# A change to a kernel

A Trainium2 kernel in raw Bass. Each change is traced through the code before it is run; then its result is given, and at the end why.

## The inputs

The reference program's inputs, by name, type and shape:

~~~text
L0_attn_inputs_embeds: float32 [16, 256, 128]
L0_attn_Wqkv: float32 [12, 384, 128]
L0_attn_bqkv: float32 [12, 384]
L0_attn_Wproj: float32 [12, 128, 128]
L0_attn_bproj: float32 [12, 128]
L0_ffn_k0: bool [256, 512]
L0_ffn_k1: bool [512, 512]
L0_ffn_k2: bool [512, 128]
L0_ffn_s0: float32 []
L0_ffn_s1: float32 []
L0_ffn_s2: float32 []
L1_attn_A_log: float32 [128, 16]
L1_attn_B_p: float32 [128, 16]
L1_attn_C_p: float32 [128, 16]
L1_attn_D_p: float32 [128]
L1_attn_W_dt: float32 [128, 128]
L1_attn_b_dt: float32 [128]
L1_ffn_w_gate: float32 [352, 128]
L1_ffn_w_up: float32 [352, 128]
L1_ffn_w_down: float32 [128, 352]
L2_attn_Wq: float32 [128, 128]
L2_attn_Wk: float32 [128, 128]
L2_attn_Wv: float32 [128, 128]
L2_attn_Wo: float32 [128, 128]
L2_ffn_Wq: float32 [128, 512]
L2_ffn_Wk: float32 [128, 512]
L2_ffn_Wv: float32 [128, 512]
L2_ffn_Wqa: float32 [128, 64]
L2_ffn_Wqb: float32 [64, 512]
L2_ffn_Wka: float32 [128, 64]
L2_ffn_Wkb: float32 [64, 512]
L2_ffn_Wg1a: float32 [128, 16]
L2_ffn_Wg1b: float32 [16, 512]
L2_ffn_bg1: float32 [512]
L2_ffn_Wg2a: float32 [128, 16]
L2_ffn_Wg2b: float32 [16, 512]
L2_ffn_bg2: float32 [512]
L2_ffn_We: float32 [128, 4]
L2_ffn_Wga: float32 [128, 64]
L2_ffn_Wgb: float32 [64, 512]
L2_ffn_norm_w: float32 [64]
L2_ffn_Wo: float32 [512, 128]
L3_attn_Wq: float32 [128, 128]
L3_attn_Wk: float32 [128, 128]
L3_attn_Wv: float32 [128, 128]
L3_attn_Wo: float32 [128, 128]
L3_attn_W_down_kv: float32 [128, 32]
L3_attn_W_up_k: float32 [32, 128]
L3_attn_W_up_v: float32 [32, 128]
L3_ffn_gate_w: float32 [16, 128]
L3_ffn_expert_bias: float32 [16]
L3_ffn_w1: float32 [16, 64, 128]
L3_ffn_b1: float32 [16, 64]
L3_ffn_w2: float32 [16, 128, 64]
L3_ffn_b2: float32 [16, 128]
L3_ffn_w3: float32 [16, 64, 128]
L3_ffn_b3: float32 [16, 64]
L3_ffn_sw1: float32 [128, 128]
L3_ffn_sb1: float32 [128]
L3_ffn_sw2: float32 [128, 128]
L3_ffn_sb2: float32 [128]
L3_ffn_sw3: float32 [128, 128]
L3_ffn_sb3: float32 [128]
~~~

## The kernel

This version passes the check below. Parts that the changes do not touch are left out, as marked.

~~~python
import concourse.bass as bass
from concourse import mybir
from contextlib import ExitStack
FP32 = mybir.dt.float32
BF16 = mybir.dt.bfloat16
ALU = mybir.AluOpType
ACT = mybir.ActivationFunctionType
AX = mybir.AxisListType
P = 128
B, T, C = 16, 256, 128
NT = B * T // P
LN_EPS = 1e-5
LAYERS = 4
ROW = 100
ONE = 24
class Chain:
    def __init__(self, engine, sem, per=0):
        self.engine, self.sem, self.per, self.n = engine, sem, per, 0
# ... lines 19 to 25 left out
def build(nc, d, out):
# ... lines 27 to 30 left out
    row = [[top.enter_context(nc.semaphore(f"row{p}_{k}")) for k in range(max(SEMS[p::2]))] for p in range(2)]
    stage = [0]
    taken = []
    def first_sem(name):
        return top.enter_context(nc.semaphore("first_" + name))
# ... lines 36 to 46 left out
    def next_stage():
        assert len(taken) == SEMS[stage[0]], (stage[0], len(taken))
        stage[0] += 1
        taken.clear()
    def ready_next(sp):
        n = stage[0] + 1
        used = row[n % 2][:SEMS[n]]
        nc.sync.sem_clear(range(used[0].num, used[-1].num + 1))
        for s in used:
            sp.sem_inc(s, ONE)
    def pipeline(eng, stages, lags, count=B):
        peel = lags + lags % 2
        for n in range(peel):
            for lag, stage in stages:
                if n >= lag:
                    stage(n - lag, (n - lag) % 2)
        with eng.Fori(peel // 2, count // 2) as i:
            for p in range(2):
                for lag, stage in stages:
                    stage(i * 2 + (p - lag), (p - lag) % 2)
        for n in range(count, count + lags):
# ... lines 68 to 73 stand in the diff
    x = sb(top, "x_res", [P, NT, C])
    xn = sb(top, "xn", [P, NT, C])
    xn_T = sb(top, "xn_T", [P, B * T])
    s_tok = sb(top, "s_tok", [P, NT, C])
    eye = sb(top, "eye", [P, P])
    win, we, cmask = sb(top, "a_win", [P, 4, P]), sb(top, "a_we", [P, 4]), sb(top, "a_cmask", [P, 384])
    rank, eb = sb(top, "rank", [P, 16]), sb(top, "r_eb", [P, 16])
    NL = 12
    W_Q, W_K, W_V, W_P, W_QN = (slice(128 * k, 128 * k + 128) for k in range(5))
    B_Q, B_V, B_P, B_K = 640, 641, 642, 643
    WCOLS = 644
    NS_ = 16
    def state_space(m):
        own = ExitStack()
        next_stage()
        NU, U, S = 4, 1024, 4
        W = T + 1
        cols, A, wdt, diag = (m[n] for n in ("cols", "A", "wdt", "diag"))
        dt = sb(own, "m_dt", [P, 2, U])
        du = sb(own, "m_du", [P, 2, S, W])
# ... lines 94 to 100 left out
        with nc.Block() as block:
            @block.sync
            def _(sp):
                ready_next(sp)
            @block.gpsimd
            def _(pool):
                nc.gpsimd.memset(a[:].rearrange("p k b t -> p (k b) t")[:, :, 0], 0.0)
                nc.gpsimd.memset(du[:].rearrange("p k b t -> p (k b) t")[:, :, 0], 0.0).then_inc(s_pad, 1)
            @block.tensor
            def _(pe):
                def step(n):
                    if n >= 1:
                        pe.wait_ge(s_dte, ONE + n)
                    for k in range(2):
                        mm = nc.tensor.matmul(ps[:, k], wdt[:], xn_T[:, U * n + 512 * k:U * n + 512 * k + 512], start=True, stop=True)
                    mm.then_inc(s_dtp, 1)
                step(0)
                for r, (n, m) in enumerate(items):
                    y = ps[:, 4 + 2 * (n % 2):6 + 2 * (n % 2)].rearrange("p b (t c) -> p (b t) c", t=4)
                    if m == 0 and n >= 2:
                        pe.wait_ge(s_yt, ONE + n - 1)
                    if m == 2 and n + 1 < NU:
                        step(n + 1)
                    pe.wait_ge(s_g, ONE + r + 1)
                    for t in range(8):
                        b, h = t // 2, P * (t % 2)
                        mm = nc.tensor.matmul(y[:, t], g[:, r % NH, b, 1 + h:1 + h + P], diag[:, m], start=(m == 0 and t % 4 == 0), stop=False)
                    mm.then_inc(s_y, 1)
                    if m == NS_ - 1:
                        for t in range(8):
                            mm = nc.tensor.matmul(y[:, t], xn_T[:, U * n + P * t:U * n + P * t + P], diag[:, NS_], start=False, stop=(t % 4 == 3))
                        mm.then_inc(s_unit, 1)
            @block.scalar
            def _(act):
# ... lines 135 to 164 left out
            def _(dve):
                def clip(n):
                    dve.wait_ge(s_dte, ONE + n + 1)
                    nc.vector.tensor_scalar(dt[:, n % 2], dt[:, n % 2], 0.001, 0.02, ALU.max, ALU.min).then_inc(s_dt, 1)
                def rise(n):
                    u = xn_T[:, U * n:U * n + U].rearrange("p (b t) -> p b t", b=S)
                    nc.vector.tensor_tensor(du[:, n % 2, :, 2:W], u[:, :, 1:T], u[:, :, 0:T - 1], ALU.subtract).then_inc(s_du, 1)
                rise(0)
                clip(0)
                for r, (n, m) in enumerate(items):
                    if m == 0:
                        dve.wait_ge(s_du0, ONE + n + 1)
                        dve.wait_ge(s_du, ONE + n + 1)
                    dve.wait_ge(s_at, ONE + r + 1)
                    if r >= NH:
                        dve.wait_ge(s_y, ONE + r - NH + 1)
                    nc.vector.tensor_tensor_scan(g[:, r % NH].rearrange("p b t -> p (b t)"), du[:, n % 2].rearrange("p b t -> p (b t)"),
                                                 a[:, r % NA].rearrange("p b t -> p (b t)"), 0.0, ALU.add, ALU.mult).then_inc(s_g, 1)
                    if m == 9 and n + 1 < NU:
                        clip(n + 1)
                        rise(n + 1)
# ... lines 186 to 193 left out
    def first_layer(xqT, wgu_T, wd_T, m):
# ... lines 195 to 232 left out
        s_x, s_eye = [first_sem(f"x{c}") for c in range(NCH)], first_sem("eye")
# ... lines 234 to 237 left out
        nc.sync.dma_start(eye[:], d["eye"]).then_inc(s_eye, 16)
# ... lines 239 to 243 left out
        s_pn, s_an, s_mean, s_turn, s_xt, s_xc, s_gram, s_S = (sem("g_" + n) for n in ("pn", "an", "mean", "turn", "xt", "xc", "gram", "S"))
# ... lines 245 to 265 left out
        before = {s: uses[n - BANKS] for n, s in enumerate(uses) if n >= BANKS}
# ... lines 267 to 284 left out
        with nc.Block() as block:
            @block.sync
            def _(sp):
# ... lines 288 to 320 left out
            def _(pe):
# ... lines 322 to 330 left out
                def turn(c):
                    if c >= 2:
                        pe.wait_ge(s_xt, ONE + c - 1)
                    for k in range(4):
                        mm = nc.tensor.transpose(ps[:, 2 + c % 2, P * k:P * k + P], xn[:, 4 * c + k], eye[:])
# ... lines 336 to 434 left out
                def back(u):
# ... lines 436 to 438 left out
                    for k in range(4):
                        mm = nc.tensor.transpose(ps[:, 4 * (u % 2) + 3, P * k:P * k + P], prod[:, P * k:P * k + P], eye[:])
                    mm.then_inc(s_tr, 1)
                def normal_T(u, at):
                    pe.wait_ge(d_n, ONE + u + 1)
                    for k in range(4):
                        mm = nc.tensor.transpose(ps[:, at, P * k:P * k + P], xn[:, 4 * u + k], eye[:])
                    mm.then_inc(s_lt, 1)
                def weights_T(at):
                    pe.wait_ge(g_wq, ONE + 1)
                    for k in range(9):
                        mm = nc.tensor.transpose(ps[:, at + k // 3, P * (k % 3):P * (k % 3) + P], wq[:, P * k:P * k + P], eye[:])
                    mm.then_inc(s_wT, 1)
                def quant_T(u, at):
                    pe.wait_ge(g_xq, ONE + u + 1)
                    for k in range(4):
                        mm = nc.tensor.transpose(ps[:, at, P * k:P * k + P], unit[:, u % 2, P * k:P * k + P], eye[:])
# ... lines 456 to 471 left out
                        b = 2 * u + k
                        nc.tensor.matmul(ps[:, mine + 1, 256 + k:257 + k], Pm[:, b], means[:, 0, b:b + 1], start=True, stop=True)
                        mm = nc.tensor.matmul(ps[:, mine + 2, 256 * k:256 * k + 256], Pm[:, b],
                                              xn_T[:, T * b:T * b + T], start=True, stop=True)
                    mm.then_inc(s_s, 1)
                    if u >= 1:
                        normal_T(u - 1, mine + 3)
                    if u == 1:
                        pe.wait_ge(d_r1, ONE + 4 * u + 3)
                        weights_T(other)
                    if u >= 2:
                        pe.wait_ge(d_r1, ONE + 4 * u + 1)
                        quant_T(u - 2, other)
                    for k in range(4):
                        for q, done in enumerate((a_hi1, a_mid1, g_lo1)):
                            pe.wait_ge(done, ONE + 4 * u + k + 1)
                            mm = nc.tensor.matmul(ps[:, mine], w2[:, k], PARTS1[:, q, k], start=(q == 0 and k == 0), stop=(q == 2 and k == 3))
                    mm.then_inc(s_g, 1)
                for u in range(NCH):
                    hidden0(u)
# ... lines 492 to 500 stand in the diff
                def moments(c, ks):
                    if ks[0] == 0:
                        dve.wait_ge(s_x[c], 16)
                    for k in ks:
                        nc.vector.bn_stats(st[:, 4 * c + k], x[:, 4 * c + k]).then_inc(s_bn, 1)
                def aggregate(c):
                    dve.wait_ge(s_bn, ONE + 4 * c + 4)
                    for k in range(4):
                        ins = nc.vector.bn_aggr(mv[:, 4 * c + k], st[:, 4 * c + k])
                    ins.then_inc(s_ag, 1)
                def shift(c):
                    dve.wait_ge(s_rs, ONE + c + 1)
                    k = slice(4 * c, 4 * c + 4)
                    nc.vector.scalar_tensor_tensor(out=nm[:, k], in0=mv[:, k, 0], scalar=-1.0, in1=rs[:, k],
                                                   op0=ALU.mult, op1=ALU.mult).then_inc(s_nm, 1)
                def centre(c):
                    dve.wait_ge(s_mean, ONE + c + 1)
                    if c >= 2:
                        dve.wait_ge(s_gram, ONE + c - 1)
                    mean = ps[:, c % 2, 0:2 * C].rearrange("p (b c) -> p b c", b=2)[:, :, None, :].broadcast_to([P, 2, 2, C])
# ... lines 521 to 544 left out
                def plus_eye(l, g):
                    dve.wait_ge(p_A, ONE + NB * l + g + 1)
                    nc.vector.tensor_tensor(Bm[:, rows(g), :], four(bank(l, "A", g)), eye[:, None, :].broadcast_to([P, G, C]),
# ... lines 548 to 566 left out
                def state_space_parameters(l):
# ... lines 568 to 575 left out
                    elif l == 10:
                        mch.settle()
                        mch.did(nc.vector.tensor_reduce(csum[:, 0:1], coef[:], AX.X, ALU.add))
                        for k in range(NS_ // 2):
                            mch.did(nc.vector.tensor_scalar(diag[:, k], eye[:], coef[:, k:k + 1], None, ALU.mult))
                    elif l == 11:
                        mch.settle()
                        mch.did(nc.vector.tensor_tensor(csum[:, 1:2], cols[:, 1:2], csum[:, 0:1], ALU.subtract))
                        for k in range(NS_ // 2, NS_):
                            mch.did(nc.vector.tensor_scalar(diag[:, k], eye[:], coef[:, k:k + 1], None, ALU.mult))
                        mch.settle()
                        mch.did(nc.vector.tensor_scalar(diag[:, NS_], eye[:], csum[:, 1:2], None, ALU.mult))
# ... lines 588 to 645 left out
                def residual(u):
                    dve.wait_ge(s_tr, ONE + u + 1)
                    xt = x[:, 4 * u:4 * u + 4, :].rearrange("p a c -> p (a c)")
                    nc.vector.tensor_tensor(xt, xt, ps[:, 4 * (u % 2) + 3], ALU.add).then_inc(d_x, 1)
# ... lines 650 to 719 left out
            def _(act):
# ... lines 721 to 837 left out
            def _(pool):
# ... lines 839 to 848 left out
                nc.gpsimd.tensor_copy(state[:, :, 2 * C:3 * C], eye[:, None, :].broadcast_to([P, B, C])).then_inc(s_acc, 1)
# ... lines 850 to 892 left out
    def fp4_ffn(xqT, wgu_T, wd_T, loads):
# ... lines 894 to 905 left out
        s_z, s_gu, s_sg, s_h, s_scale, s_unit, s_step, s_round, s_q = (
            sem("q1_" + n) for n in ("z", "gu", "sg", "h", "scale", "unit", "step", "round", "q"))
        s_T, s_hT, s_dn, s_gs, s_gm, s_x, s_bn, s_ag, s_ln, s_rs, s_nm, s_n, s_xp, s_xt = (
            sem("q1_" + n) for n in ("T", "hT", "dn", "gs", "gm", "x", "bn", "ag", "ln", "rs", "nm", "n", "xp", "xt"))
        s_pre = sem("q1_pre")
        GATE, UP, TURN, DOWN, NORM = 0, 2, 4, 6, 7
        flat = lambda a: a.rearrange("p t f -> p (t f)")
        LAST = 8
        with nc.Block() as block:
            @block.sync
            def _(sp):
                for dst, src in loads:
                    sp.dma_start(dst, src).then_inc(s_pre, 16)
                ready_next(sp)
                sp.wait_ge(s_pre, ONE + 16 * len(loads))
            @block.tensor
            def _(pe):
                def gate_up(n):
                    if n >= 1:
                        pe.wait_ge(s_h, ONE + n)
                    for bank, w in ((GATE, wgu_T[:, 0:F1]), (UP, wgu_T[:, F1:2 * F1])):
# ... lines 927 to 929 left out
                def turn(n):
                    pe.wait_ge(s_q, ONE + n + 1)
                    if n >= 1:
                        pe.wait_ge(s_hT, ONE + n)
                    for t in range(2):
                        for k in range(KC):
                            mm = nc.tensor.transpose(ps[:, TURN + t, P * k:P * k + P], q[:, n % 2, t, P * k:P * k + P], eye[:])
                    mm.then_inc(s_T, 1)
                def down(n):
                    pe.wait_ge(s_hT, ONE + n + 1)
                    if n >= 1:
                        pe.wait_ge(s_gs, ONE + n)
                    for t in range(2):
                        for k in range(KC):
                            mm = nc.tensor.matmul(ps[:, DOWN, C * t:C * t + C], hT[:, n % 2, t, P * k:P * k + P], wd_T[:, k],
                                                  start=(k == 0), stop=(k == KC - 1))
                    mm.then_inc(s_dn, 1)
                def normal_T(m):
                    pe.wait_ge(s_n, ONE + m + 1)
                    if m >= 1:
                        pe.wait_ge(s_xt, ONE + m)
# ... lines 951 to 966 stand in the diff
                def gate(n):
                    act.wait_ge(s_gu, ONE + 2 * n + 1)
                    if n >= 2:
                        act.wait_ge(s_h, ONE + n - 1)
                    nc.scalar.activation(sg[:, n % 2], ps[:, GATE:GATE + 2, 0:F1], ACT.Silu).then_inc(s_sg, 1)
                def turned(n):
                    act.wait_ge(s_T, ONE + n + 1)
                    if n >= 2:
                        act.wait_ge(s_dn, ONE + n - 1)
                    nc.scalar.activation(hT[:, n % 2], ps[:, TURN:TURN + 2, 0:FH], ACT.Copy).then_inc(s_hT, 1)
                def result(n):
                    act.wait_ge(s_dn, ONE + n + 1)
                    if n >= 2:
                        act.wait_ge(s_x, ONE + n - 1)
                    nc.scalar.activation(gs[:, n % 2], ps[:, DOWN, 0:T], ACT.Silu).then_inc(s_gs, 1)
                def deviations(m):
                    k = slice(4 * m, 4 * m + 4)
                    act.wait_ge(s_ag, ONE + m + 1)
                    nc.scalar.activation(rs[:, k], mv[:, k, 1], ACT.Ln, bias=eps[:, 0:1]).then_inc(s_ln, 1)
                    act.wait_ge(s_ln, ONE + m + 1)
# ... lines 987 to 1018 left out
            def _(dve):
                def product(n):
# ... lines 1021 to 1024 left out
                    nc.vector.tensor_tensor(h[:, n % 2], sg[:, n % 2], ps[:, UP:UP + 2, 0:F1], ALU.mult).then_inc(s_h, 1)
                def scales(n):
                    amax, scale, inv = (sc[:, n % 2, k] for k in range(3))
                    dve.wait_ge(s_h, ONE + n + 1)
# ... lines 1029 to 1069 left out
            def _(pool):
                def to_units(n):
                    pool.wait_ge(s_scale, ONE + 4 * n + 4)
                    nc.gpsimd.tensor_tensor(blocks(flat(unit[:, n % 2])), blocks(flat(h[:, n % 2])), spread16(sc[:, n % 2, 2]), ALU.mult).then_inc(s_unit, 1)
                def to_scale(n):
                    pool.wait_ge(s_round, ONE + 2 * n + 2)
                    if n >= 2:
                        pool.wait_ge(s_T, ONE + n - 1)
                    nc.gpsimd.tensor_tensor(q[:, n % 2, :, 0:F1].rearrange("p t (b s) -> p t b s", s=16),
                                            unit[:, n % 2].rearrange("p t (b s) -> p t b s", s=16),
                                            sc[:, n % 2, 1].rearrange("p (t b) -> p t b", t=2)[:, :, :, None].broadcast_to([P, 2, NBK, 16]),
                                            ALU.mult).then_inc(s_q, 1)
                def residual(n):
                    rows = slice(2 * n, 2 * n + 2)
                    g = gs[:, n % 2].rearrange("p (a c) -> p a c", a=2)
                    pool.wait_ge(s_gs, ONE + n + 1)
                    nc.gpsimd.tensor_tensor(g, g, s_tok[:, rows], ALU.mult).then_inc(s_gm, 1)
                    pool.wait_ge(s_gm, ONE + n + 1)
                    nc.gpsimd.tensor_tensor(x[:, rows], x[:, rows], g, ALU.add).then_inc(s_x, 1)
                pool.wait_ge(s_z, ONE + 1)
                for n in range(B + LAST):
                    if 0 <= n - 3 < B:
                        residual(n - 3)
                    if n < B:
                        to_units(n)
                    if 0 <= n - 1 < B:
                        to_scale(n - 1)
# ... lines 1097 to 1120 left out
    def causal_attention(elog, gates, gw, raw, loads):
# ... lines 1122 to 1135 left out
        with nc.Block() as block:
            @block.sync
            def _(sp):
                for dst, src in loads:
                    sp.dma_start(dst, src).then_inc(s_pre, 16)
                ready_next(sp)
                sp.wait_ge(s_pre, ONE + 16 * len(loads))
            @block.tensor
            def _(pe):
# ... lines 1145 to 1159 left out
                def turn(n):
# ... lines 1161 to 1163 left out
                    for k in range(3):
                        mm = nc.tensor.transpose(ps[:, 4 + p, P * k:P * k + P], lg[:, n % 3, P * k:P * k + P], eye[:])
                    mm.then_inc(s_pt, 1)
                def weigh(n):
                    p, v = n % 2, qv[:, n % 4, T:2 * T]
                    pe.wait_ge(s_pte, over(n))
                    pe.wait_ge(s_so, over(n - 2))
                    nc.tensor.matmul(ps[:, 6 + p, 0:C], pT[:, p, T:384], v[:, 0:C], start=True, stop=True)
                    nc.tensor.matmul(ps[:, 6 + p, C:2 * C], pT[:, p, 0:P], v[:, 0:C], start=True, stop=False)
                    nc.tensor.matmul(ps[:, 6 + p, C:2 * C], pT[:, p, P:T], v[:, C:2 * C], start=False, stop=True).then_inc(s_pv, 1)
                nc.tensor.matmul(ps[:, 0, 0:P], win[:, 0], win[:, 1], start=True, stop=True)
                nc.tensor.matmul(ps[:, 0, P:2 * P], win[:, 2], win[:, 3], start=True, stop=True).then_inc(s_fold, 1)
                pe.wait_ge(s_wt, ONE + 1)
                for s in range(B + 3):
                    if 0 <= s - 3 < B:
                        turn(s - 3)
                    if s < B:
                        project(s)
                    if 0 <= s - 1 < B:
                        scores(s - 1)
                    if s == B:
                        pe.wait_ge(s_pre, ONE + 16 * len(loads))
                        pe.wait_ge(s_qe, over(B - 1))
# ... lines 1187 to 1192 stand in the diff
                    act.wait_ge(s_q, over(n))
                    act.wait_ge(s_pv, over(n - 4))
                    nc.scalar.activation(qv[:, n % 4], ps[:, n % 2], ACT.Copy).then_inc(s_qe, 1)
                def exponentials(n):
                    a = lg[:, n % 3]
                    act.wait_ge(s_max, over(n))
                    nc.scalar.activation(a[:, 0:T], a[:, 0:T], ACT.Exp, bias=nm[:, n, 1:2], accum_out=rs[:, n, 1:2])
                    nc.scalar.activation(a[:, T:384], a[:, T:384], ACT.Exp, bias=nm[:, n, 0:1], accum_out=rs[:, n, 0:1]).then_inc(s_exp, 1)
                def take_probs(n):
                    act.wait_ge(s_pt, over(n))
                    act.wait_ge(s_pv, over(n - 2))
                    nc.scalar.activation(pT[:, n % 2], ps[:, 4 + n % 2, 0:384], ACT.Copy).then_inc(s_pte, 1)
                act.wait_ge(s_fold, ONE + 1)
                nc.scalar.activation(wqk[:], ps[:, 0, 0:P], ACT.Copy, scale=float(C) ** -0.5)
                nc.scalar.activation(wvo[:], ps[:, 0, P:2 * P], ACT.Copy).then_inc(s_wt, 1)
                for s in range(B + 3):
                    if 0 <= s - 3 < B:
                        take_probs(s - 3)
                    if s < B:
                        take(s)
                    if 0 <= s - 2 < B:
                        exponentials(s - 2)
                    if s == B + 1:
                        act.wait_ge(s_lora, ONE + 1)
                        nc.scalar.activation(gw["q2"][:], ps[:, 0], ACT.Copy)
                act.wait_ge(s_sub, ONE + 1)
                nc.scalar.activation(ex[:], ex[:], ACT.Exp).then_inc(s_eexp, 1)
            @block.vector
            def _(dve):
# ... lines 1222 to 1260 left out
            def _(pool):
                nc.gpsimd.memset(gates[:, :, :, NE:32], 0.0)
        own.close()
    def gated_linear_attention(gates, gw, loads):
# ... lines 1265 to 1293 left out
        s_yp, s_ys, s_p1, s_x, s_bn, s_bna, s_l1, s_rs, s_xn, s_xp, s_xt = (
            sem("gl_" + n) for n in ("yp", "ys", "p1", "x", "bn", "bna", "l1", "rs", "xn", "xp", "xt"))
        s_zero, s_pre, s_fm, s_lp, s_low = (sem("gl_" + n) for n in ("zero", "pre", "fm", "lp", "low"))
        E_, QK, SC, PR, O_ = 0, (1, 2), (3, 4), (5, 6), 7
# ... lines 1298 to 1300 left out
        between = {2: (("xt", -2, 0),), 5: (("y", -1, 0),), 6: (("v", 1, 0),), 7: (("v", 1, 1),)}
        after = {0: (("z", 1, 0), ("z", 1, 1)),
                 1: (("z", 1, 2), ("z", 1, 3)),
                 2: (("k", 1, 0), ("k", 1, 1)),
                 3: (("mT", 1, 0), ("ms", -1, 1)),
                 4: (("same", 1, 0), ("pp", 1, 0)),
                 5: (("g", 0, 0), ("g", 0, 1)),
                 6: (),
                 7: (("ms", 0, 0), ("low", 2, 0))}
        within = lambda units, b: [(kind, b + ahead, part) for kind, ahead, part in units if 0 <= b + ahead < B]
        slots = [(-2, NJ - 1)] + [(b, j) for b in range(-1, B + 2) for j in range(NJ)]
        turns = [u for b, j in slots for u in within(between.get(j, ()), b) + within(after[j], b)]
        place = {u: n for n, u in enumerate(turns)}
        bank_of = lambda u: PR[place[u] % 2]
        done_by = {"z": (s_z, 4), "k": (s_kx, 2), "mT": (s_mt, 1), "same": (s_sm, 1), "pp": (s_pp, 1), "v": (s_v, 2), "g": (s_g, 2),
                   "ms": (s_mln, 2), "y": (s_ys, 1), "xt": (s_xt, 1), "low": (s_low, 1)}
        with nc.Block() as block:
            @block.sync
            def _(sp):
                for dst, src in loads:
                    sp.dma_start(dst, src).then_inc(s_pre, 16)
                ready_next(sp)
                sp.wait_ge(s_pre, ONE + 16 * len(loads))
            @block.tensor
            def _(pe):
                def emptied(u):
                    n = place[u]
                    if n >= 2:
# ... lines 1329 to 1336 stand in the diff
                    if kind == "low":
                        for i in range(3):
                            for t in range(2):
                                mm = nc.tensor.matmul(bank[64 * t:64 * t + 64, P * i:P * i + P], gw["first"][:, i], tok(t), start=True, stop=True,
                                                      tile_position=(0, 64 * t))
                        mm.then_inc(s_lp, 1)
                    elif kind == "v":
                        if part == 0:
                            mm = nc.tensor.matmul(bank, tok(0), gw["v"][:], start=True, stop=True)
                        else:
                            for half in range(2):
                                at = 64 - 64 * half
                                mm = nc.tensor.matmul(bank[at:at + 64], tok(1)[:, 64 * half:64 * half + 64], gw["v"][:], start=True, stop=True,
                                                      tile_position=(0, at))
                        mm.then_inc(s_vp, 1)
                    elif kind == "mT":
                        for t in range(2):
                            mm = nc.tensor.transpose(bank[0:64, P * t:P * t + P], gates[:, 2 * b + t].rearrange("p k e -> p (k e)"), eye[:])
                        mm.then_inc(s_mtp, 1)
                    elif kind == "ms":
                        pe.wait_ge(s_sq, ONE + 2 * b + part + 1)
                        nc.tensor.matmul(bank, blk[:], sq[:, part], start=True, stop=True).then_inc(s_msp, 1)
                    elif kind == "y":
                        pe.wait_ge(s_on, ONE + 2 * b + 2)
                        for t in range(2):
                            for f in range(NF):
                                mm = nc.tensor.matmul(bank[:, C * t:C * t + C], og[:, f, P * t:P * t + P], wo[:, f], start=(f == 0), stop=(f == NF - 1))
                        mm.then_inc(s_yp, 1)
                    else:
                        pe.wait_ge(s_xn, ONE + b + 1)
                        for t in range(2):
                            mm = nc.tensor.transpose(bank[:, P * t:P * t + P], stg[:, b % 2, t], eye[:])
# ... lines 1369 to 1374 stand in the diff
                    a = low[:, b % 2]
                    if kind in ("z", "k", "g"):
                        pe.wait_ge(s_low, ONE + b + 1)
                    if kind == "z":
                        for t in range(2):
                            R = slice(64 * t + 16 * part, 64 * t + 16 * part + 32)
                            nc.tensor.matmul(banks[t], a[R, 2], gw["zb"][R], start=True, stop=True, tile_position=(R.start, 0)).then_inc(s_zp, 1)
                    elif kind == "k":
                        for t in range(2):
                            R = slice(64 * t, 64 * t + 64)
                            nc.tensor.matmul(banks[t], a[R, 0], gw["kb"][R], start=True, stop=True, tile_position=(R.start, 0)).then_inc(s_kp, 1)
                    elif kind == "g":
                        for f in range(NF):
                            for t in range(2):
                                R = slice(64 * t, 64 * t + 64)
                                mm = nc.tensor.matmul(banks[t][:, P * f:P * f + P], gw["gb"][R, P * f:P * f + P], a[R, 1], start=True, stop=True,
                                                      tile_position=(R.start, 0))
                                if f == NF - 1:
                                    mm.then_inc(s_gp, 1)
                    else:
# ... lines 1395 to 1408 left out
                def decays(J):
# ... lines 1410 to 1419 left out
                    four = ps[:, E_].rearrange("p (r c) -> p r c", r=4)
                    for t in range(2):
                        if kind == 0:
                            mm = nc.tensor.matmul(ps[:, E_, 129 * t:129 * t + 129], gk[:, p, kind, t, F], mids[:, t], start=True, stop=True)
# ... lines 1424 to 1434 left out
                    else:
                        for t in range(2):
                            mm = nc.tensor.transpose(bank[:, T + P * t:T + P * t + P], k2[:, p, t, F], eye[:])
# ... lines 1438 to 1452 left out
                def values(n):
# ... lines 1454 to 1461 left out
                    for t in range(2):
                        for hh in range(2):
                            hc = slice(DK * (2 * f + hh), DK * (2 * f + hh) + DK)
                            mm = nc.tensor.matmul(ps[DK * hh:DK * hh + DK, O_, col + P * t:col + T], v[:, b % 2, t, hc], A[:, hh, T * t:T + P * t],
                                                  start=(t == 0), stop=(t == 1), tile_position=(0, DK * hh))
                    mm.then_inc(s_av, 1)
                for b, j in slots:
# ... lines 1469 to 1471 left out
                    for u in within(between.get(j, ()), b):
# ... lines 1473 to 1486 left out
            def _(act):
                def exps(J):
# ... lines 1489 to 1492 left out
                    if J % 2 == 0:
                        nc.scalar.activation(EX[:, 0, 0:T], ps[:, E_, 1:T + 1], ACT.Exp)
                        nc.scalar.activation(ec[:], ps[:, E_, 0:T + 2:T + 1], ACT.Exp)
                        nc.scalar.activation(EX[:, 0, T:2 * T], ps[:, E_, 1:T + 1], ACT.Exp, scale=-1.0).then_inc(s_ex, 1)
                    else:
                        nc.scalar.activation(two(EX[:, 1])[:, 0:3:2], two(ps[:, E_]), ACT.Exp)
                        nc.scalar.activation(EX[:, 1, T:2 * T], ps[:, E_, 0:T], ACT.Exp, scale=-1.0).then_inc(s_ex, 1)
# ... lines 1500 to 1533 left out
                def square(m):
# ... lines 1535 to 1537 left out
                    nc.scalar.activation(sq[:, m % 2], ps[:, O_], ACT.Square).then_inc(s_sq, 1)
# ... lines 1539 to 1555 left out
                def turned(b):
                    act.wait_ge(s_xp, ONE + b + 1)
                    nc.scalar.activation(xn_T[:, T * b:T * b + T], ps[:, bank_of(("xt", b, 0)), 0:T], ACT.Copy).then_inc(s_xt, 1)
# ... lines 1559 to 1604 left out
            def _(dve):
# ... lines 1606 to 1660 left out
                def gated(m):
# ... lines 1662 to 1666 left out
                    nc.vector.tensor_tensor(og[:, 2 * h:2 * h + 2].rearrange("p f t -> p (f t)"), ps[:, O_],
# ... lines 1668 to 1706 left out
            def _(pool):
# ... lines 1708 to 1774 left out
    def latent_attention(rlog, wl):
# ... lines 1776 to 1796 left out
        with nc.Block() as block:
            @block.sync
            def _(sp):
                ready_next(sp)
            @block.tensor
            def _(pe):
# ... lines 1803 to 1843 left out
                def turn(s, r):
# ... lines 1845 to 1854 left out
                    for k in range(4):
                        g, t = 2 * gp + k // 2, k % 2
                        mm = nc.tensor.transpose(ps[:, 4 + r % 2, P * k:P * k + P], lg[:, s % LG, g, t, P * c:P * c + P], eye[:])
                    mm.then_inc(s_t, 1)
                def weigh(s):
                    b, n = s // 4, s % 4
                    if n == 0:
                        pe.wait_ge(s_v, ONE + b + 1)
                        if b >= 1:
                            pe.wait_ge(s_on, ONE + b)
                    pe.wait_ge(s_ta, ONE + 3 * s + 3)
                    pe.wait_ge(s_td, ONE + s + 1)
                    for c in range(2):
                        for of_sums in range(2):
                            for g in range(4):
                                R = slice(32 * g, 32 * g + 32)
                                wts = ones8[:, n, :] if of_sums else v[:, b % 2, c, P * n + 32 * g:P * n + 32 * g + 32]
                                mm = nc.tensor.matmul(ps[R, 6, T * of_sums:T * of_sums + T], wts, pT[:, s % 2, c, g // 2, T * (g % 2):T * (g % 2) + T],
                                                      start=(n == 0 and c == 0 and not of_sums), stop=(n == 3 and c == 1 and of_sums == 1),
                                                      tile_position=(0, 32 * g))
# ... lines 1875 to 1880 stand in the diff
                    if s < NS:
                        score(s)
                    if 0 <= s - L < NS:
                        turn(s - L, 2)
                        turn(s - L, 3)
                    if 0 <= s - L - 1 < NS:
                        weigh(s - L - 1)
                    if s % 4 == 0 and s // 4 < B:
                        values(s // 4)
                    if s % 4 == 2 and s // 4 + 1 < B:
                        queries_keys(s // 4 + 1)
                    if s % 4 == 1 and s >= 9:
                        project_out((s - 9) // 4)
            @block.scalar
            def _(act):
                act.wait_ge(s_lat, ONE + 1)
                nc.scalar.activation(lat[:], ps[0:32, 0, 0:P], ACT.Copy).then_inc(s_late, 1)
                nc.scalar.activation(wq[:], wq[:], ACT.Copy, scale=float(C) ** -0.5)
                act.wait_ge(s_fold, ONE + 1)
                nc.scalar.activation(wkv[:].rearrange("p a c -> p (a c)"), ps[:, 1, 0:2 * P], ACT.Copy).then_inc(s_wt, 1)
# ... lines 1901 to 1952 left out
            def _(dve):
                def copy(s):
                    dve.wait_ge(s_t, ONE + 4 * s + 2)
                    if s >= 2:
                        dve.wait_ge(s_av, ONE + s - 1)
                    nc.vector.tensor_copy(pT[:, s % 2, 0, 1], ps[:, 5]).then_inc(s_td, 1)
                def clip(s):
                    dve.wait_ge(s_s, ONE + s + 1)
                    if s >= LG:
                        dve.wait_ge(s_t, ONE + 4 * (s - LG + 1))
                    nc.vector.tensor_scalar(lg[:, s % LG].rearrange("p g t k -> p (g t k)"), ps[:, 0:4].rearrange("p g k -> p (g k)"),
                                            -CLAMP, CLAMP, ALU.max, ALU.min).then_inc(s_clip, 1)
                def maximum(s):
                    dve.wait_ge(s_dec, ONE + s + 1)
                    nc.vector.tensor_reduce(nm[:, s % LG], lg[:, s % LG].rearrange("p g t k -> p (g t) k"), AX.X, ALU.max, negate=True).then_inc(s_max, 1)
                def normalise(b):
                    dve.wait_ge(s_ri, ONE + b + 1)
                    if b >= 2:
                        dve.wait_ge(s_wo, ONE + b - 1)
                    nc.vector.tensor_tensor(oT[:, b % 2], ps[:, 6, 0:T], ri[:, b % 2], ALU.mult).then_inc(s_on, 1)
                for s in range(SLOTS):
                    if 0 <= s - L < NS:
                        copy(s - L)
                    if s % 4 == 0 and s >= 8:
                        normalise((s - 8) // 4)
                    if s < NS:
                        clip(s)
                    if 0 <= s - 1 < NS:
                        maximum(s - 1)
            @block.gpsimd
            def _(pool):
                def mask_keys(b):
                    pool.wait_ge(s_q, ONE + b + 1)
                    nc.gpsimd.tensor_tensor(kp[:, b % 2], qT[:, b % 2, 1, None, :].broadcast_to([P, 4, T]),
                                            kmask[:, :, None].broadcast_to([P, 4, T]), ALU.mult).then_inc(s_k, 1)
                for p in range(2):
                    ins = nc.gpsimd.memset(v[:, p], 0.0)
                ins.then_inc(s_zero, 1)
                mask_keys(0)
                for s in range(NS):
                    pool.wait_ge(s_clip, ONE + s + 1)
                    nc.gpsimd.tensor_tensor(lg[:, s % LG].rearrange("p g t k -> p g (t k)"), lg[:, s % LG].rearrange("p g t k -> p g (t k)"),
                                            decay[:].rearrange("p t k -> p (t k)")[:, None, :].broadcast_to([P, 4, 2 * T]), ALU.mult).then_inc(s_dec, 1)
                    if s % 4 == 2 and s // 4 + 1 < B:
                        mask_keys(s // 4 + 1)
        own.close()
    def route(rlog, gates, wts):
        own = ExitStack()
        next_stage()
        top, tmp, den = (sb(own, "r_" + n, [P, NT]) for n in ("top", "tmp", "den"))
        hot, hot2, sg, bi = (sb(own, "r_" + n, [P, NT, NX]) for n in ("hot", "hot2", "sg", "bi"))
        s_ch, s_sig, s_w = (sem("r_" + n) for n in ("ch", "sig", "w"))
        v = rlog.rearrange("p (t e) -> p t e", e=NX)
        b = lambda a: a[:, :, None].broadcast_to([P, NT, NX])
        with nc.Block() as block:
            @block.sync
            def _(sp):
                for n in ("w1", "w3", "w2", "b1", "b3", "b2"):
# ... lines 2011 to 2016 stand in the diff
                nc.gpsimd.memset(gates[:, :, NX], 1.0)
            @block.scalar
            def _(act):
                nc.scalar.activation(sg[:], v, ACT.Sigmoid).then_inc(s_sig, 1)
            @block.vector
            def _(dve):
                ch = Chain(dve, s_ch)
                ch.did(nc.vector.tensor_tensor(bi[:], v, eb[:, None, :].broadcast_to([P, NT, NX]), ALU.add))
                ch.settle()
                first_largest(ch, bi[:], NX, rank, top[:], hot[:], tmp[:])
                ch.did(nc.vector.scalar_tensor_tensor(out=bi[:], in0=hot[:], scalar=-3e38, in1=bi[:], op0=ALU.mult, op1=ALU.add))
                ch.settle()
                first_largest(ch, bi[:], NX, rank, top[:], hot2[:], tmp[:])
                ch.did(nc.vector.tensor_tensor(hot[:], hot[:], hot2[:], ALU.add))
                ch.settle()
                dve.wait_ge(s_sig, ONE + 1)
                ch.did(nc.vector.tensor_tensor(sg[:], sg[:], hot[:], ALU.mult))
                ch.settle()
                ch.did(nc.vector.tensor_reduce(den[:], sg[:], AX.X, ALU.add))
                ch.settle()
                ch.did(nc.vector.tensor_scalar(den[:], den[:], 1e-10, None, ALU.add))
                ch.settle()
                ch.did(nc.vector.reciprocal(den[:], den[:]))
                ch.settle()
                nc.vector.tensor_tensor(gates[:, :, 0:NX], sg[:], b(den), ALU.mult)
        own.close()
    def experts_ffn(gates, wts):
# ... lines 2044 to 2059 left out
        s_gt, s_gte, s_z1, s_z3, s_a, s_m, s_h, s_y, s_g, s_p, s_x, s_out = (
            sem("x_" + n) for n in ("gt", "gte", "z1", "z3", "a", "m", "h", "y", "g", "p", "x", "out"))
        with nc.Block() as block:
            @block.sync
            def _(sp):
                def gate_out(u):
                    sp.wait_ge(s_gte, ONE + u + 1)
                    sp.dma_start(gate_rows.ap()[u], gT[0:NX, u % 2]).then_inc(s_gd[u % 2], 16)
                    sp.wait_ge(s_gd[u % 2], ONE + 16 * (u // 2) + 16)
                def gate_in(u, half, js):
                    return sp.dma_start(gb[64 * half:64 * half + 64, u % 2, js, :],
                                        gate_rows.ap()[u].rearrange("(j h) t -> h j t", h=2)[half, None, js].broadcast_to([64, js.stop - js.start, U]))
                gate_out(0)
                for j in range(NG_):
                    for half in range(2):
                        gate_in(0, half, slice(j, j + 1)).then_inc(s_first[j], 16)
                for u in range(NU):
                    if u + 1 < NU:
                        gate_out(u + 1)
                        if u >= 1:
                            sp.wait_ge(s_m, ONE + NG_ * u)
                        for half in range(2):
                            gate_in(u + 1, half, slice(0, NG_)).then_inc(s_gb[(u + 1) % 2], 16)
                    sp.wait_ge(s_x, ONE + u + 1)
                    sp.dma_start(out.rearrange("(t p) c -> p t c", p=P)[:, 4 * u:4 * u + 4, :], x[:, 4 * u:4 * u + 4, :]).then_inc(s_out, 16)
                sp.wait_ge(s_out, ONE + 16 * NU)
            @block.tensor
            def _(pe):
                def turn_gates(u):
                    if u >= 1:
                        pe.wait_ge(s_gte, ONE + u)
                    for k in range(4):
                        mm = nc.tensor.transpose(ps[:, 7, P * k:P * k + P], gates[:, 4 * u + k, :], eye[:])
                    mm.then_inc(s_gt, 1)
                def hidden(u, j):
# ... lines 2095 to 2099 left out
                    if r >= 2:
                        pe.wait_ge(s_h, ONE + r - 1)
                    nc.tensor.matmul(ps[:, 2 + r % 2], w3[:, j], tok, start=True, stop=True).then_inc(s_z3, 1)
                def down(u):
                    pe.wait_ge(s_h, ONE + (u + 1) * NB)
# ... lines 2105 to 2122 left out
            def _(act):
                def take_gates(u):
                    act.wait_ge(s_gt, ONE + u + 1)
                    if u >= 2:
                        act.wait_ge(s_y, ONE + u - 1)
                        act.wait_ge(s_gd[u % 2], ONE + 16 * (u // 2))
                    nc.scalar.activation(gT[:, u % 2], ps[:, 7], ACT.Copy).then_inc(s_gte, 1)
                def result(u):
                    act.wait_ge(s_y, ONE + u + 1)
                    if u >= 2:
                        act.wait_ge(s_x, ONE + u - 1)
                    nc.scalar.activation(gs[:, u % 2], ps[:, 6], ACT.Silu).then_inc(s_g, 1)
                take_gates(0)
                for u in range(NU):
                    for j in range(NB):
                        r = NB * u + j
                        act.wait_ge(s_z1, ONE + r + 1)
                        if r >= 2:
                            act.wait_ge(s_h, ONE + r - 1)
                        nc.scalar.activation(a1[:, r % 2], ps[:, r % 2], ACT.Silu, bias=b1[:, j:j + 1]).then_inc(s_a, 1)
                        if j == 2 and u >= 1:
                            result(u - 1)
                        if j == 6 and u + 1 < NU:
                            take_gates(u + 1)
                result(NU - 1)
            @block.vector
            def _(dve):
# ... lines 2150 to 2156 left out
                for u in range(NU):
                    for j in range(NB):
# ... lines 2159 to 2172 left out
                        nc.vector.scalar_tensor_tensor(out=h[:, u % 2, j], in0=ps[:, 2 + r % 2], scalar=b3[:, j:j + 1], in1=gated[:, r % 2],
                                                       op0=ALU.add, op1=ALU.mult).then_inc(s_h, 1)
# ... lines 2175 to 2189 left out
def host_layout(v):
# ... lines 2191 to 2193 left out
    d = {"x": f["L0_attn_inputs_embeds"].reshape(B * T, C), "eye": np.eye(P, dtype=np.float32)}
# ... lines 2195 to 2228 left out
    d["g2_blk"] = (np.kron(np.eye(2), np.ones((64, 64))) / 64.0).astype(np.float32)
# ... lines 2230 to 2258 left out
~~~

## The check

Each version is built for the chip and then run in the instruction-level simulator with its race detector on. The run must end, and the outputs must be finite and agree with the reference within bounds. A version can fail by a data race, a semaphore race, a deadlock, NaN or inf, wrong values, a read of memory that it has not written, or a refusal by the build. The simulator fills memory that was never written with NaN and refuses most reads of bytes that still belong to an earlier tile.

## Change 1, to the kernel above

~~~diff
--- before.py
+++ after.py
@@ -68,6 +68,9 @@
             for lag, stage in stages:
                 if n - lag < count:
                     stage(n - lag, (n - lag) % 2)
+    def keep_clock(n, spare):
+        for _ in range(n):
+            nc.tensor.matmul(spare, eye[:], eye[:], start=True, stop=True)
     def pair(name):
         return [sem(name + "_even"), sem(name + "_odd")]
     ps = top.enter_context(nc.psum_tensor("ps", [P, 8, 512], FP32))
@@ -492,9 +495,13 @@
                     if u >= 1:
                         back(u - 1)
                     rest(u)
+                spare = ps[:, 3, 0:P]
+                keep_clock(8, spare)
                 back(NCH - 1)
                 quant_T(NCH - 2, 1)
+                keep_clock(18, spare)
                 normal_T(NCH - 1, 0)
+                keep_clock(30, spare)
                 quant_T(NCH - 1, 2)
             @block.vector
             def _(dve):
@@ -951,16 +958,26 @@
                     for k in range(4):
                         mm = nc.tensor.transpose(ps[:, NORM, P * k:P * k + P], xn[:, 4 * m + k], eye[:])
                     mm.then_inc(s_xp, 1)
+                spare = ps[:, UP, 0:P]
                 pe.wait_ge(s_z, ONE + 1)
                 gate_up(0)
                 for n in range(B + LAST):
+                    ending = n >= B
+                    if n == B:
+                        pe.wait_ge(s_h, ONE + B)
                     if 0 <= n - 2 < B:
+                        if ending:
+                            keep_clock(7, spare)
                         turn(n - 2)
                     if n + 1 < B:
                         gate_up(n + 1)
                     if 0 <= n - 2 < B:
+                        if ending:
+                            keep_clock(7, spare)
                         down(n - 2)
                     if n % 2 == 0 and 0 <= n // 2 - 3 < B // 2:
+                        if n // 2 - 3 >= B // 2 - 2:
+                            keep_clock(16, spare)
                         normal_T(n // 2 - 3)
             @block.scalar
             def _(act):
@@ -1187,6 +1204,7 @@
                         nc.tensor.matmul(ps[:, 0], raw["la"][:], raw["lb"][:], start=True, stop=True).then_inc(s_lora, 1)
                     if 0 <= s - 3 < B:
                         weigh(s - 3)
+                keep_clock(12, ps[:, 4, 0:P])
             @block.scalar
             def _(act):
                 def take(n):
@@ -1329,8 +1347,10 @@
                         kind, b, part = turns[n - 2]
                         s, per = done_by[kind]
                         pe.wait_ge(s, ONE + per * b + part + 1)
+                ends = {("y", B - 1, 0): 16, ("xt", B - 1, 0): 34, ("xt", B - 2, 0): 12}
                 def project(u):
                     kind, b, part = u
+                    keep_clock(ends.get(u, 0), ps[:, E_, 0:P])
                     emptied(u)
                     bank = ps[:, bank_of(u)]
                     tok = lambda t: xn_T[:, T * b + P * t:T * b + P * t + P]
@@ -1369,6 +1389,8 @@
                         mm.then_inc(s_xp, 1)
                 def project_two(u, w):
                     kind, b, part = u
+                    if b == 0 and kind != "g":
+                        keep_clock(8, ps[:, O_, 0:P])
                     emptied(u)
                     emptied(w)
                     banks = [ps[:, bank_of(u)], ps[:, bank_of(w)]]
@@ -1875,6 +1897,7 @@
                     mm.then_inc(s_av, 1)
                 queries_keys(0)
                 for s in range(SLOTS):
+                    keep_clock({0: 16, 1: 4, 2: 14, 3: 10}.get(s, 0), ps[:, 6, 0:P])
                     if 0 <= s - L < NS:
                         turn(s - L, 0)
                         turn(s - L, 1)
@@ -2011,6 +2034,9 @@
                     sp.dma_start(wts[n][:], d["x3_" + n]).then_inc(s_w, 16)
                 ready_next(sp)
                 sp.wait_ge(s_w, ONE + 16 * 6)
+            @block.tensor
+            def _(pe):
+                keep_clock(90, ps[:, 0, 0:P])
             @block.gpsimd
             def _(pool):
                 nc.gpsimd.memset(gates[:, :, NX + 1:P], 0.0)
~~~

### Trace

1. The diff in order.
 - `keep_clock(n, spare)`: n fp32 matmuls `eye` by `eye`, `start=True, stop=True`, no increment, no wait.
 - `first_layer`, PE tail: 8, 18 and 30 of them into bank 3, columns 0:128.
 - `fp4_ffn`, PE: one new wait `s_h >= ONE + B`, fillers into `UP` = bank 2.
 - `causal_attention`, PE end: 12 into bank 4.
 - `gated_linear_attention`: fillers into `E_` = bank 0 near the end, and into `O_` = bank 7 for b = 0.
 - `latent_attention`: fillers into bank 6 at s = 0..3.
 - `route`: a new tensor block, 90 into bank 0.

2. Legality of the helper. Stationary and moving operands are `eye` [128,128] FP32 in SBUF, and the output is 128 fp32 columns of one bank, 512 bytes. The Trainium skill's PSUM page allows one bank per matmul and fp32 output. `eye` is loaded under `s_eye` in the first stage, and every filler there follows PE transposes that already read it. No printed line writes it again. The same page says `start=True` clears the written bits of the whole 2 KiB bank, so an open accumulation group or a pending reader in the chosen bank is what matters below.

3. `first_layer`, bank 3. NCH = 8. `back(u)` writes bank `4 * (u % 2) + 3`: back(6) writes 3, back(7) writes 7. `residual(6)` on DVE reads bank 3 after `s_tr >= ONE + 7`. Can the first 8 fillers meet that read? They follow the u = 7 trip, where back(6) comes before rest(7). The printed part with `normal_T(u - 1, mine + 3)` makes PE wait `d_n >= ONE + 7`, the normalised x of unit 6. That value comes from x after residual(6), so the bank 3 read is finished. It must also lie after back(6), or it could never be met, so it is in rest(7).

4. Another bank 3 use: normal_T(5, 3) at u = 6 is overwritten already by back(6), which the previous code orders. At u = 7 `mine` is 4, so this trip's groups at `mine` to `mine + 2` lie in banks 4 to 6 and normal_T(6) in 7; its groups at `other + j` lie in banks 0 to 3, and the waits on `a_hi1, a_mid1, g_lo1` before the `w2` matmuls put their reads behind PE. The tail uses back(7) bank 7, quant_T(6, 1), normal_T(7, 0), quant_T(7, 2). None is bank 3, so the 18 and the 30 meet nobody either. The lines of DVE and ACT between are left out, but a reader of bank 3 needs a producer there.

5. `fp4_ffn`, the wait. `product(n)` increments `s_h` once, 16 in all, so ONE + 16 = 40 is reachable. Could it hang? PE at n = 16 waits for product(15) before turn(14). In a steady trip n, gate_up(n+1) waits `ONE + n + 1`, that is product(n), after only turn(n-2) has been issued. Shifted, product(15) may need at most turn(13), issued in trip 15, and gate_up(15) was issued in trip 14. No cycle comes from that pattern; the DVE loop order is left out but unchanged and, for `product`, uniform in n.

6. `fp4_ffn`, bank 2. The reader is `ps[:, UP:UP + 2, 0:F1]` in product. The fillers under `ending` run at n = 16 and 17 (n - 2 < 16). The 16-fillers need n // 2 - 3 >= 6: n = 18 gives 6, n = 20 gives 7. All follow the wait at n = 16, and gate_up(15) was the last writer. Turn is in 4 and 5, down in 6, normal in 7, so the groups of `down` keep their bits.

7. `causal_attention`, bank 4. turn(14) writes bank 4, turn(15) bank 5, and take_probs on ACT reads them. The fillers come after the loop. At s = 18 weigh(15) waits `s_pte, over(15)`; ACT increments that in order (the PSUM page calls its queue strict FIFO), so take_probs(14) has read bank 4. The last folding, of `raw["la"]` and `raw["lb"]`, uses bank 0. The DVE lines 1222 to 1260 are left out, and no printed producer gives them bank 4.

8. GLA, bank 0. `ends` units: ("xt", 14, 0) comes at slot (16, 2), ("y", 15, 0) at (16, 5), ("xt", 15, 0) at (17, 2). The last decays belong to b = 15. Does ACT still read `ps[:, E_]` in exps at (16, 2)? ("ms", 15, 1) at (16, 3) needs squares of the last two f blocks in O_, so their values are issued around or before (16, 2), and their scores, which consume EX, earlier. The waits in the scores lines are left out; the data they need pass through exps, so PE is behind the last read. This is the tightest place of the diff. For the y and xt of b = 15, `s_on` and `s_xn` of the last batch would be further behind; the fillers precede that unit's own waits, but ms(15, 1) with `s_sq >= ONE + 32` is already passed at (16, 3).

9. GLA, bank 7. project_two handles z, k, g and an else branch, while project holds low, v, mT, ms, y, xt; the else is then same with pp. For b = 0 these are at slots (-1, 0), (-1, 1), (-1, 2) and (-1, 4). O_ is written by values(n), for b >= 0, which needs v(0), issued at (-1, 6) and (-1, 7). So no value exists in bank 7 and no group is open. The g pair at (0, 5), when O_ is live, is excluded by `kind != "g"`.

10. Latent, bank 6. weigh(s - L - 1) holds one group open over n = 0..3. A filler at s = 3 would destroy it if weigh(0) were issued at s <= 2, that is L <= 1. L is not printed. Test: `weigh(4)` waits `s_on >= ONE + 1`, from normalise(0) in DVE slot 8, after copy(8 - L), which needs turn(8 - L) of PE slot 8. weigh(4) is at PE slot L + 5. With L = 2 it is slot 7, before turn(6) at slot 8, and the passing code would hang; L = 1 hangs likewise. Hence L >= 3, weigh(0) is at slot 4 or later, and the fillers at 0..3 are all before it. Its `start` at c = 0 clears the bits again. Scores take 0..3 and turns 4, 5. The bank of queries_keys is left out; a full bank of q and k beside these leaves 7.

11. `route`, bank 0. Is `rlog` PSUM? Latent covers banks 0:4, 4, 5, and all 512 columns of 6, while projections need another bank; logits of 32 by NX surviving there do not fit, so SBUF is implied. No engine in the route block touches `ps`. Earlier and later uses of bank 0 are in other blocks, each closed like every stage.

12. Semaphores: no filler increments, and only `s_h` gained a waiter. `taken` counts are untouched, since no semaphore is created. SBUF and PSUM allocations do not grow.

13. Weighing. No step found a certain fault. The riskiest access is the filler into `E_` at (16, 2), closed by the dependency of the last scores on EX, with the wait itself unprinted; next is bank 6, closed by the `s_on` argument. The forecast is that the version will finish with unchanged values.

Verdict before the run: it passes the check (chance of passing: 84 in 100).

### Result

The version passed the check. It also gave the right result on a Trainium2 chip.

## Why change 1 passed

A near version failed with a data race:

~~~text
PsumBankConflict: PSUM bank conflict (core 0): Activation READ(ps) and the earlier PE WRITE(ps) both use PSUM bank 6, partitions 0-31, and nothing orders them: the earlier instruction is PE instruction #3104 and engine Activation is only synchronized with PE instructions through #3093.
Prior Instruction I-7174 :  PE Matmult out=[dt.float32@ps_set+3328:[[4096, 128], [1, 128]]] in=[dt.float32@eye_set:[[128, 128], [1, 128]], dt.float32@eye_set:[[128, 128], [1, 128]]] start_tensor_calc=True stop_tensor_calc=True tile_size=(128, 128) tile_position=(0, 0) 
[cut]
~~~

From that version to this one:

~~~diff
--- before.py
+++ after.py
@@ -959,9 +959,11 @@
                         mm = nc.tensor.transpose(ps[:, NORM, P * k:P * k + P], xn[:, 4 * m + k], eye[:])
                     mm.then_inc(s_xp, 1)
-                spare = ps[:, DOWN, T:T + P]
+                spare = ps[:, UP, 0:P]
                 pe.wait_ge(s_z, ONE + 1)
                 gate_up(0)
                 for n in range(B + LAST):
-                    ending = n + 1 >= B
+                    ending = n >= B
+                    if n == B:
+                        pe.wait_ge(s_h, ONE + B)
                     if 0 <= n - 2 < B:
                         if ending:
@@ -1203,5 +1205,5 @@
                     if 0 <= s - 3 < B:
                         weigh(s - 3)
-                keep_clock(12, ps[:, 6, T:T + P])
+                keep_clock(12, ps[:, 4, 0:P])
             @block.scalar
             def _(act):
~~~

The tightest printed place is the tail of `fp4_ffn`. Its fillers carry no wait, so their bank must already be free. They write `ps[:, UP, 0:P]`, bank 2. Its last writer is gate_up(15) in trip 14 and its last reader is product(15). `pe.wait_ge(s_h, ONE + B)`, value 40, stands before the first filler in trip 16 and orders that read.

The near version had `spare = ps[:, DOWN, T:T + P]` and `ending = n + 1 >= B`. The message's output offset 3328 is 6 * 512 + 256: bank 6, column T. ACT's `result` reads `ps[:, DOWN, 0:T]` after `s_dn`. The fillers come after a `down` and before the next one's `pe.wait_ge(s_gs, ONE + n)`. In trip 15, for example, they follow down(12) and nothing orders them with result(12). The columns are disjoint but the bank is the same. The deciding rule, bank by quadrant and not address, is in the message and in the Trainium skill's PSUM page.

The attention filler had the same address, but that stage's ACT block is printed and none of its lines reads bank 6, so the message's pair is not there; the attention filler alone is not run. Its new bank 4 is safe because weigh(15) waits `s_pte, over(15)`, after take_probs(14) in ACT's FIFO.

The trace in hindsight. The forecast was right. Steps 5 and 6 decided it: they found the new wait reachable at 40 and every bank 2 filler behind product(15). Step 10's bound L >= 3 recounts correctly: with L = 2, weigh(4) in slot 7 would need turn(6) of slot 8. Steps 4, 7, 8, 10 and 11 rested in part on left-out lines or inference: the value of `mine`, the DVE lines of attention, the waits of the scores in GLA, the bank of `queries_keys`, and where `rlog` lives. Step 5's claim about the DVE order was also a guess. The pass settles these for the simulator, and the chip gave the right result as well. Step 13 ranked `E_` as riskiest, while the near run failed on bank 6, in `fp4_ffn`.

To carry over. When unwaited filler matmuls are added to keep the PE clock up, check that every other engine's read or write of the whole target bank is ordered either before the first filler or after the last; unused columns of a bank still being read give no protection.
